# Macaron block: half feed-forward, linear attention, half feed-forward with group-quantised weights

A Trainium2 kernel in raw Bass, and a series of changes to it. Each change is traced through the code, then its result is given.

The kernel runs a half-weighted feed-forward, a ReLU linear attention and a second half-weighted feed-forward over 4 blocks of 4 token tiles, and keeps the residual stream in `xs`. The sync queue loads, transposes and stores by DMA; the tensor engine fills `gate_ps`, `up_ps`, `proj_ps` and `sum_ps`; the scalar and vector engines empty them; and gpsimd computes the inverse roots and loads weight pieces. Activations are split into a high and a low fp16 half, transposed by DMA and accumulated together. Each gate and up pair takes one number `j` and each projection one `use`, and counting semaphores such as `gate_used`, `up_used`, `proj_done` and `proj_used`, offset by `CREDIT` on the freeing side, order writers and readers of each bank. The first 32 pairs rotate through three banks per side, the third lying in `proj_ps`.

## The inputs

The reference program's inputs, by name, type and shape:

~~~text
L0_attn_x: float32 [4, 512, 512]
L0_attn_w_qkv: float32 [1536, 512]
L0_attn_w_proj: float32 [512, 512]
L0_attn_b_proj: float32 [512]
L0_ffn_w_gate_up: float32 [4096, 512]
L0_ffn_w_proj: float32 [512, 2048]
~~~

## The kernel

This version passes the check below. Parts that the changes do not touch are left out, as marked.

~~~python
from contextlib import ExitStack
import concourse.bass as bass
from concourse import mybir
F32, F16, BF16 = mybir.dt.float32, mybir.dt.float16, mybir.dt.bfloat16
U16, U32 = mybir.dt.uint16, mybir.dt.uint32
ALU, ACT, AX = mybir.AluOpType, mybir.ActivationFunctionType, mybir.AxisListType
P = 128
BLOCKS, TOK, D = 4, 512, 512
HID = 2048
TILES = TOK // P
DC = D // P
HC = HID // P
QH = HID // 512
PIECE = 1024
GU_PIECES, PIECES = 16, 24
PE_TURNED = 6
WARM = 32
UNITS = 16
HEAD = 32
HPG = P // HEAD
HEADS = DC * HPG
V_W = HEAD + 1
KV_W = HPG * V_W
V_TILE = HEADS * V_W
V_AT = TILES * D
Q_AT = V_AT + TILES * V_TILE
HALF_AT = Q_AT + DC * TOK
CREDIT = 2
XN, HN = 2.0 ** 11, 2.0 ** 10
GU_OUT = 1.0 / XN
FFN_OUT = 0.5 / HN
WA, QK = 2.0 ** 12, 2.0 ** 8
QKV_OUT = QK / (XN * WA)
EARLY = 8
LAYER = BLOCKS * TILES
FFN_TILES = 2 * LAYER
def pair(i, q):
    if i < EARLY:
        return q * EARLY + i
    return 4 * i + q + (10 * BLOCKS if i >= LAYER else 0)
def bank_free(j):
    return j if j < 4 * EARLY else j + 1
def gu_out(i):
    return -GU_OUT if TILES <= i < EARLY else GU_OUT
def att_pair(b):
    return 4 * LAYER + 10 * b
def square_no(i, q):
    return (q * EARLY + i if i < EARLY else 4 * i + q) + 1
def pairs_until(p):
    return ((2, 4, 6, 7))[p - 4] if 4 <= p < 8 else 0 if p < 4 else 8 + 5 * (p - 7) // 4 if p < PIECES else 4 * EARLY
NORM_STEP = 4,4,5,5
TURN_X1 = (9, 9, 10, 11)
def act_signs(p):
    return p < PE_TURNED
def norms(p):
    return [t for t in range(TILES) if NORM_STEP[t] == p]
def step_pairs(p, behind=0, before=None):
    first = max(0, pairs_until(p - 1) - (behind if before is None else before))
    last = max(0, pairs_until(p) - behind)
    return [divmod(j, EARLY) for j in range(first, last if p < PIECES else 4 * EARLY)]
BEHIND = {i: (i - 2,) for i in range(18, FFN_TILES)}
BEHIND.update({8: (4,), 9: (5,), 10: (6, 7), 11: (8,), 12: (9, 10), 13: (11,), 14: (12,), 15: (13,), 16: (), 17: ()})
def proj_uses():
    ffn, kv, att, at = {}, {}, {}, 0
    for i in range(4):
        ffn[i] = at
        at += 1
    for i in range(EARLY, LAYER):
        for k in BEHIND[i]:
            ffn[k] = at
# ... lines 71 to 93 left out
FFN_USE, KV_USE, ATT_USE = proj_uses()
def units_summed(i, q=None):
    first, count = {8: (0, 6), 9: (6, 6), 10: (12, 4)}.get(i, (0, 0))
    cuts = [first + count * k // QH for k in range(QH + 1)]
    return range(cuts[0], cuts[QH]) if q is None else range(cuts[q], cuts[q + 1])
def units_cut(i):
    return range(4 * (i - 12), 4 * (i - 12) + 4) if 12 <= i < LAYER else range(0)
class Steps:
    def __init__(self, engine, sem):
        self.engine, self.sem, self.n = engine, sem, 0
    def done(self, instruction):
        instruction.then_inc(self.sem, 1)
        self.n += 1
        self.engine.wait_ge(self.sem, self.n)
def macaron_kernel(nc, x_in, w_qkv, w_proj, b_proj, w_gate_up, w_down, out):
    ctx = ExitStack()
    def sb(name, shape, dt):
        return ctx.enter_context(nc.sbuf_tensor(name, shape, dt))
    def pb(name, shape, dt):
        return ctx.enter_context(nc.psum_tensor(name, shape, dt))
    def sem(name):
        return ctx.enter_context(nc.semaphore(name))
    with ctx:
# ... lines 117 to 153 left out
        def slot(i):
            return slots[:, (i % 8) * HID:(i % 8 + 1) * HID]
        def h_rows(i, q):
            return slot(i)[:, q * 512:(q + 1) * 512]
        def h_halves(i):
            rows = slot(i - 1).bitcast(F16) if i else xn[:, :, :, :].rearrange("p t r n -> p (t r n)")
            return rows.rearrange("p (r n) -> p r n", r=2)
        def h_turned(i):
            if i == 0:
                cols = att_w[:, 3 * HC * 256:4 * HC * 256]
            elif i == 1:
                cols = att_w[:, 0:HC * 256]
            else:
                cols = slot(i - 2).bitcast(F16)
            return cols.rearrange("p (r j q) -> p r j q", r=2, j=HC)
        def bank(ps, j):
            if j < 4 * EARLY and j % 3 == 2:
                return proj_ps[:, 0 if ps is gate_ps else 1, :]
            return ps[:, (j % 3 if j < 4 * EARLY else j) % 2, :]
        def silu_rows(j):
            if j < 4 * EARLY and j % 3 == 2:
                return o_buf[:, 1, :]
            return silu[:, (j % 3 if j < 4 * EARLY else j) % 2, :]
        def xT(m):
            return xT1 if m == 1 else xT0
        def k_tile(t):
            return slots[:, t * D:(t + 1) * D]
        def v_tile(t):
            return slots[:, V_AT + t * V_TILE:V_AT + (t + 1) * V_TILE].rearrange("p (h m) -> p h m", h=HEADS)
        def q_chunk(g):
            return slots[:, Q_AT + g * TOK:Q_AT + (g + 1) * TOK]
        def out_half(t):
            return slots[:, HALF_AT + t * 2 * KV_W:HALF_AT + (t + 1) * 2 * KV_W]
        oT = slot(4).bitcast(F16).rearrange("p (t r k q) -> p t r k q", t=TILES, r=2, k=DC)
        on = slot(6).bitcast(F16).rearrange("p (t r n) -> p t r n", t=TILES, r=2)
        def region(first, dt):
            return att_w[:, first:first + 1024].bitcast(dt)
        def w_raw(p):
            return slot(5 + p // 2)[:, PIECE * (p % 2):PIECE * (p % 2 + 1)]
        ident = slot(4)[:, PIECE:PIECE + P]
        w_row = (aw_raw[:, 0, :].bitcast(BF16), aw_raw[:, 1, :].bitcast(BF16),
                 aw_hl[:, :, :].rearrange("p r n -> p (r n)").bitcast(BF16), bias[:, :].bitcast(BF16))
        w_size = [region(1024 * i, BF16) for i in range(4)]
        w_scale = [region(1024 * i, BF16) for i in (4, 5, 6)]
        w_kept = [region(1024 * i, BF16) for i in (7, 8)]
        w_sign = [region(1024 * i, BF16) for i in (9, 15, 10, 11)]
        w_turn = [region(1024 * i, BF16) for i in (12, 13, 14)]
        gate_ps = pb("gate_ps", [P, 2, 512], F32)
        up_ps = pb("up_ps", [P, 2, 512], F32)
        proj_ps = pb("proj_ps", [P, 2, D], F32)
        sum_ps = pb("sum_ps", [P, PIECE], F32)
        x0_here = [sem(f"x0_here{t}") for t in range(TILES)]
        x_here = [sem(f"x_here{b}") for b in range(BLOCKS)]
        bias_here = sem("bias_here")
        first_here = [sem(f"first_here{p}") for p in range(PE_TURNED)]
        row_here = [sem(f"row_here{i}") for i in range(4)]
        wt_here = [sem(f"wt_here{i}") for i in range(3)]
        xT_here = [sem(f"xT_here{t}") for t in range(TILES)]
        hT_here = [sem(f"hT_here{r}") for r in range(2)]
        oT_here = [sem(f"oT_here{t}") for t in range(TILES)]
        aw_here = [sem(f"aw_here{i}") for i in range(2)]
        awT_here = [sem(f"awT_here{i}") for i in range(2)]
        out_stored = sem("out_stored")
        consts = sem("consts")
        blocks_set = sem("blocks_set")
        ident_zero = sem("ident_zero")
        ident_done = sem("ident_done")
# ... lines 221 to 266 left out
        proj_v = w_proj.rearrange("(u q) d -> u q d", q=P)
        def x_tile(b, t):
            return xs[:, TILES * D * b + t * D:TILES * D * b + (t + 1) * D]
        def weights_place(p):
# ... lines 271 to 276 left out
        def piece_source(p):
            if p < GU_PIECES:
                return gu_v[:, :, p, :]
            return down_v[(p - GU_PIECES) // 2][:, PIECE * (p % 2):PIECE * (p % 2 + 1)]
        def wait_sign(engine, p):
            by_act = sum(act_signs(k) for k in range(p + 1))
            if act_signs(p):
                engine.wait_ge(sign_done, by_act)
            else:
                engine.wait_ge(bits_done, p + 1 - by_act)
        block = ctx.enter_context(nc.Block())
        @block.sync
        def _(sp):
            def load_x(b):
                sp.dma_start(xs[:, TILES * D * b:TILES * D * (b + 1)].rearrange("p (t d) -> p t d", t=TILES),
                             x_v[b]).then_inc(x_here[b], 16)
# ... lines 293 to 309 left out
            def turn_h(i):
                if i:
                    for r in range(2):
                        sp.wait_ge(hT_here[r], 16 * i)
                if i == 0:
                    for t in range(TILES):
                        sp.wait_ge(xT_here[t], 32)
                    sp.wait_ge(size_done, PIECES)
                    for p in range(PIECES - 3, PIECES):
                        wait_sign(sp, p)
                    sp.wait_ge(wq_done, PIECES - 2)
                if i == 1:
                    sp.wait_ge(wq_done, PIECES)
                if i == LAYER:
                    for t in range(TILES):
                        sp.wait_ge(oT_here[t], 16 * BLOCKS)
                for r, done in enumerate((hi_done, lo_done)):
                    sp.wait_ge(done, 4 * i + 4)
                    sp.dma_start_transpose(h_turned(i)[:, r, :, :], h_halves(i)[:, r, :]).then_inc(hT_here[r], 16)
            def turn_output(b, t):
                sp.wait_ge(olo_done, TILES * b + t + 1)
                sp.wait_ge(proj_done, (ATT_USE[b - 1, t] if b else FFN_USE[14]) + 1)
                sp.dma_start_transpose(oT[:, t, :, :, :].rearrange("p r k q -> p (r k) q"),
                                       on[:, t, :, :].rearrange("p r n -> p (r n)")).then_inc(oT_here[t], 16)
            def load_unit(u):
                src = qkv_v[u] if u < 12 else proj_v[u - 12]
                sp.dma_start(aw_raw[:, u % 2, :], src).then_inc(aw_here[u % 2], 16)
            def turn_unit(u):
                sp.wait_ge(awlo_done, u + 1)
                sp.dma_start_transpose(att5[:, :, :, u, :].rearrange("p r k m -> p (r k) m"),
                                       aw_cut[u % 2].rearrange("p r n -> p (r n)")).then_inc(awT_here[u % 2], 16)
            def store(i):
                b, t = divmod(i - LAYER, TILES)
                sp.wait_ge(proj_used, FFN_USE[i] + 1 + CREDIT)
                sp.dma_start(out_v[b, t], x_tile(b, t)).then_inc(out_stored, 16)
            for t in range(2):
                sp.dma_start(x_tile(0, t), x_v[0][:, t]).then_inc(x0_here[t], 16)
            for t in range(TILES):
                turn_x(0, t)
# ... lines 349 to 357 left out
            turn_h(2)
            sp.wait_ge(up_done, 4 * EARLY)
            load_x(3)
            turn_x(2, 0)
# ... lines 362 to 369 left out
            for i in range(EARLY, LAYER):
                for u in units_cut(i):
# ... lines 372 to 376 left out
                    if u + 2 < UNITS:
                        load_unit(u + 2)
                if i > EARLY:
                    turn_h(i - 1)
                turn_x(i // TILES + 1, i % TILES)
            for b in range(BLOCKS):
                if b == 0:
                    turn_h(LAYER - 1)
                    for k in range(2):
                        sp.wait_ge(awT_here[k], 16 * UNITS // 2)
                    sp.dma_start(bias[:, :], b_proj.rearrange("(o n) -> o n", o=1).broadcast_to([P, D]))\
                      .then_inc(bias_here, 16)
                for t in range(TILES):
                    turn_x(5 + b, t)
                for t in range(TILES):
                    turn_output(b, t)
            for i in range(LAYER, FFN_TILES):
                if i > LAYER:
                    turn_h(i - 1)
                if i < LAYER + 3 * TILES:
                    turn_x((i - LAYER) // TILES + 9, i % TILES)
                if i >= LAYER + 3:
                    store(i - 3)
            turn_h(FFN_TILES - 1)
            for i in range(FFN_TILES - 3, FFN_TILES):
                store(i)
            sp.wait_ge(out_stored, 16 * LAYER)
        @block.gpsimd
        def _(pool):
            nc.gpsimd.memset(ident, 0.0).then_inc(ident_zero, 1)
            nc.gpsimd.memset(neg_half[:, :], -0.5).then_inc(consts, 1)
            pool.wait_ge(ident_zero, 1)
            nc.gpsimd.affine_select(out=ident, in_=ident, compare_op=ALU.not_equal, fill=1.0, base=0,
                                    pattern=[[-1, P]], channel_multiplier=1).then_inc(ident_done, 1)
            pool.wait_ge(consts, 1)
            def rstd(m, t):
                pool.wait_ge(ve_done, TILES * m + t + 1)
                nc.gpsimd.tensor_tensor(rs[:, t:t + 1], ve[:, t:t + 1], neg_half[:, :], ALU.pow).then_inc(rs_done, 1)
            def inverse(i):
                k = i % 8
                pool.wait_ge(ms_done, i + 1)
                nc.gpsimd.tensor_tensor(inv[:, k:k + 1], ms[:, k:k + 1], neg_half[:, :], ALU.pow).then_inc(inv_done, 1)
            def load_piece(p):
                if p >= PE_TURNED + 4:
                    pool.wait_ge(wt_here[(p - 4) % 3], 16 * ((p - 4 - PE_TURNED) // 3 + 1))
                rows, src = w_row[p % 4], piece_source(p)
                if p < GU_PIECES:
                    rows = rows.rearrange("p (s d) -> p s d", s=2)
                nc.gpsimd.dma_start(rows, src).then_inc(row_here[p % 4], 16)
            for t in range(TILES):
                rstd(0, t)
            pool.wait_ge(first_here[4], 16)
            load_piece(PE_TURNED)
            load_piece(PE_TURNED + 1)
            pool.wait_ge(x_here[1], 16)
            load_piece(PE_TURNED + 2)
            load_piece(PE_TURNED + 3)
            for t in range(TILES):
                rstd(1, t)
                if t:
                    load_piece(PE_TURNED + 3 + t)
            for p in range(PE_TURNED + 7, PIECES):
                load_piece(p)
            nc.gpsimd.memset(kv_rhs[:, :, :], 0.0).then_inc(kv_zeroed, 1)
            for i in range(EARLY):
                inverse(i)
                if 3 <= i < 7:
                    rstd(2, i - 3)
            for i in range(EARLY, LAYER):
                rstd(i // TILES + 1, i % TILES)
                if i == 11:
                    pool.wait_ge(gmax_done, 1)
                    nc.gpsimd.partition_all_reduce(gall[:, :], gmax[:, :], P, bass.bass_isa.ReduceOp.max)\
                      .then_inc(gall_done, 1)
                inverse(i)
            for m in range(5, 9):
                for t in range(TILES):
                    rstd(m, t)
            for i in range(LAYER, FFN_TILES):
                if i < LAYER + 3 * TILES:
                    rstd((i - LAYER) // TILES + 9, i % TILES)
                inverse(i)
        @block.scalar
        def _(act):
            act.sem_inc(gate_used, CREDIT)
            def x_high(m, t):
# ... lines 463 to 465 left out
                if m == 2 and t == 0:
                    for r in range(2):
                        act.wait_ge(hT_here[r], 16)
                if m == 1:
                    act.wait_ge(rs_done, TILES + t + 1)
# ... lines 471 to 474 left out
            def centred(t):
                act.wait_ge(ve_done, TILES + t + 1)
                act.wait_ge(xn_done, TILES + t - 1)
                nc.scalar.activation(lnx[:, t % 2, :], x_tile(1, t), ACT.Identity, scale=-1.0,
                                     bias=mv[:, 2 * t:2 * t + 1]).then_inc(lnx_done, 1)
            def silu_gate(i, q):
                j = pair(i, q)
                act.wait_ge(gate_done, j + 1)
                act.wait_ge(up_used, bank_free(j))
                nc.scalar.activation(silu_rows(j), bank(gate_ps, j), ACT.Silu, scale=gu_out(i))\
                  .then_inc(gate_used, 1)
            def square(i, q):
                j = pair(i, q)
                act.wait_ge(up_used, j + 1 + CREDIT)
                if j:
                    act.wait_ge(sq_done, square_no(i, q) - 1)
                if i == LAYER and q == 0:
                    act.wait_ge(olo_done, LAYER)
                nc.scalar.activation(junk, h_rows(i, q), ACT.Square, accum_out=ssq[:, i % 8, q:q + 1])\
                  .then_inc(sq_done, 1)
# ... lines 495 to 504 left out
            def load_first(p):
                nc.scalar.dma_start(w_raw(p).rearrange("p (s d) -> p s d", s=2), piece_source(p))\
                  .then_inc(first_here[p], 16)
# ... lines 508 to 514 left out
            def first_signs(p):
                if p >= 4:
                    act.wait_ge(wq_done, p - 3)
                for s in range(2):
                    last = nc.scalar.activation(w_sign[p % 4][:, 512 * s:512 * s + 512], proj_ps[:, s, :], ACT.Sign)
                last.then_inc(sign_done, 1)
# ... lines 521 to 527 left out
            def signs(p):
                if p < PE_TURNED:
                    first_signs(p)
                elif p < PIECES and act_signs(p):
                    act.wait_ge(wq_done, p - 3)
                    nc.scalar.activation(w_sign[p % 4], w_turn[p % 3], ACT.Sign).then_inc(sign_done, 1)
            def group_means(p):
                if p < PIECES:
                    act.wait_ge(sums_done, p + 1)
                    if p >= 3:
                        act.wait_ge(kept_done, p - 2)
                    nc.scalar.activation(w_scale[p % 3], sum_ps[:, :], ACT.Copy, scale=1.0 / 64).then_inc(s_done, 1)
# ... lines 540 to 542 left out
            for t in (2, 3):
                nc.scalar.dma_start(x_tile(0, t), x_v[0][:, t]).then_inc(x0_here[t], 16)
            for p in range(1, PE_TURNED):
                load_first(p)
# ... lines 547 to 597 left out
            def cut_high(u):
                act.wait_ge(aw_here[u % 2], 16 * (u // 2 + 1 + UNITS // 2))
                if u >= 2:
                    act.wait_ge(awT_here[u % 2], 16 * (u // 2))
                nc.scalar.activation(aw_cut[u % 2][:, 0, :], aw_raw[:, u % 2, :], ACT.Copy, scale=r_unit[:, u:u + 1])\
                  .then_inc(awhi_done, 1)
            def load_unit(u):
                if u >= 2:
                    act.wait_ge(abs_done, u - 1)
                src = qkv_v[u] if u < 12 else proj_v[u - 12]
                nc.scalar.dma_start(aw_raw[:, u % 2, :], src).then_inc(aw_here[u % 2], 16)
# ... lines 609 to 632 left out
            def output_high(b, t):
                act.wait_ge(up_used, att_pair(b) + 6 + t + 1 + CREDIT)
                if b:
                    act.wait_ge(oT_here[t], 16 * b)
                elif t == 0:
                    for r in range(2):
                        act.wait_ge(hT_here[r], 16 * LAYER)
                nc.scalar.activation(on[:, t, 0, :], o_buf[:, t % 2, :], ACT.Copy).then_inc(ohi_done, 1)
            for b in range(BLOCKS):
# ... lines 642 to 657 left out
                for t in range(TILES):
                    j = att_pair(b) + 6 + t
                    act.wait_ge(gate_done, j + 1)
                    if b:
                        act.wait_ge(olo_done, TILES * b)
                    nc.scalar.activation(out_half(t), gate_ps[:, j % 2, 0:2 * KV_W], ACT.Copy).then_inc(gate_used, 1)
                    if t:
                        output_high(b, t - 1)
# ... lines 666 to 671 left out
        def _(dve):
# ... lines 673 to 678 left out
            def ln_stats(m, t):
# ... lines 680 to 683 left out
                elif m < 8:
                    dve.wait_ge(proj_used, FFN_USE[4 * (m - 4) + t] + 1 + CREDIT)
                else:
                    dve.wait_ge(xb_done, 4 * (m - 8) + t + 1)
# ... lines 688 to 691 left out
            def ln_apply(m, t):
                dve.wait_ge(rs_done, TILES * m + t + 1)
                if TILES * m + t >= 2:
                    dve.wait_ge(xn_done, TILES * m + t - 1)
                nc.vector.tensor_scalar(lnx[:, t % 2, :], x_tile(m % 4, t), mv[:, 2 * t:2 * t + 1], rs[:, t:t + 1],
                                        ALU.subtract, ALU.mult).then_inc(lnx_done, 1)
            def x_low(m, t):
                dve.wait_ge(xhi_done, TILES * m + t + 1)
                if m == 1:
                    nc.vector.scalar_tensor_tensor(out=xn[:, t, 1, :], in0=lnx[:, t % 2, :], scalar=rs[:, t:t + 1],
                                                   in1=xn[:, t, 0, :], op0=ALU.mult, op1=ALU.subtract)\
                      .then_inc(xn_done, 1)
                    return
                nc.vector.tensor_tensor(xn[:, t, 1, :], lnx[:, t % 2, :], xn[:, t, 0, :], ALU.subtract)\
                  .then_inc(xn_done, 1)
            def hidden(i, q):
                j = pair(i, q)
                dve.wait_ge(up_done, j + 1)
                dve.wait_ge(gate_used, j + 1 + CREDIT)
                nc.vector.scalar_tensor_tensor(out=h_rows(i, q), in0=bank(up_ps, j), scalar=gu_out(i),
                                               in1=silu_rows(j), op0=ALU.mult, op1=ALU.mult).then_inc(up_used, 1)
            def mean_squares(i):
                k = i % 8
                dve.wait_ge(sq_done, square_no(i, 3))
                nc.vector.tensor_reduce(out=ss[:, k:k + 1], in_=ssq[:, k, :], axis=AX.X, op=ALU.add).then_inc(ss_done, 1)
                dve.wait_ge(ss_done, i + 1)
                nc.vector.tensor_scalar(ms[:, k:k + 1], ss[:, k:k + 1], HN ** -2.0 / HID, 1.1920929e-07 * HN ** -2.0,
                                        ALU.mult, ALU.add).then_inc(ms_done, 1)
            def h_low(i, q):
                dve.wait_ge(hi_done, 4 * i + q + 1)
                nc.vector.scalar_tensor_tensor(out=h_halves(i)[:, 1, q * 512:(q + 1) * 512], in0=h_rows(i, q),
                                               scalar=inv[:, i % 8:i % 8 + 1],
                                               in1=h_halves(i)[:, 0, q * 512:(q + 1) * 512], op0=ALU.mult,
                                               op1=ALU.subtract).then_inc(lo_done, 1)
            def ffn_out(i):
                use = FFN_USE[i]
                tile = x_tile(i // TILES % BLOCKS, i % TILES)
                dve.wait_ge(proj_done, use + 1)
                nc.vector.scalar_tensor_tensor(out=tile, in0=proj_ps[:, use % 2, :], scalar=FFN_OUT, in1=tile,
                                               op0=ALU.mult, op1=ALU.add).then_inc(proj_used, 1)
            def att_out(b, t):
                use = ATT_USE[b, t]
                tile = x_tile(b, t)
                dve.wait_ge(proj_done, use + 1)
                nc.vector.scalar_tensor_tensor(out=tile, in0=proj_ps[:, use % 2, :], scalar=y_scale[:, 0:1], in1=tile,
                                               op0=ALU.mult, op1=ALU.add).then_inc(proj_used, 1)
                dve.wait_ge(proj_used, use + 1 + CREDIT)
                nc.vector.tensor_tensor(tile, tile, bias[:, :], ALU.add).then_inc(xb_done, 1)
            def least_scale(p):
                if p < PIECES:
                    dve.wait_ge(s_done, p + 1)
                    nc.vector.tensor_scalar(w_scale[p % 3], w_scale[p % 3], 1e-8, None, ALU.max).then_inc(clip_done, 1)
            def difference(p):
                dve.wait_ge(clip_done, p + 1)
                nc.vector.tensor_tensor(w_scale[p % 3], w_scale[p % 3], w_size[p % 4], ALU.subtract)\
                  .then_inc(diff_done, 1)
            def over_half(p):
                dve.wait_ge(diff_done, p + 1)
                if p >= 2:
                    dve.wait_ge(wq_done, p - 1)
                nc.vector.tensor_tensor(w_kept[p % 2], w_size[p % 4], w_scale[p % 3], ALU.is_gt).then_inc(over_done, 1)
            def near(p):
                nc.vector.tensor_tensor(w_scale[p % 3], w_size[p % 4], w_scale[p % 3], ALU.add).then_inc(near_done, 1)
            def kept(p):
                dve.wait_ge(over_done, p + 1)
                dve.wait_ge(near_done, p + 1)
                nc.vector.tensor_tensor(w_kept[p % 2], w_kept[p % 2], w_scale[p % 3], ALU.mult).then_inc(kept_done, 1)
            def sign_bits(p):
                if p < PIECES and not act_signs(p):
                    dve.wait_ge(wt_here[p % 3], 16 * ((p - PE_TURNED) // 3 + 1))
                    dve.wait_ge(wq_done, p - 3)
                    nc.vector.tensor_scalar(w_sign[p % 4].bitcast(U16), w_turn[p % 3].bitcast(U16), 0x8000, None,
                                            ALU.bitwise_and).then_inc(bits_done, 1)
# ... lines 765 to 811 left out
                if n:
                    h_low((n + 1) // 2, 2 * (n - 1) % QH)
                    h_low((n + 1) // 2, 2 * (n - 1) % QH + 1)
                if n == 1:
                    mean_squares(2)
            mean_squares(3)
            for i in range(3, EARLY):
                if i + 1 < EARLY:
                    mean_squares(i + 1)
                if i < 7:
                    ln_stats(2, i - 3)
                for q in range(QH):
                    h_low(i, q)
                    if i < 7 and q == 1:
                        ln_apply(2, i - 3)
                if i < 7:
                    x_low(2, i - 3)
                if i >= 4:
                    ffn_out(i - 4)
            def largest_row_sums():
                dve.wait_ge(abs_done, UNITS)
                nc.vector.tensor_reduce(out=gmax[:, 0:1], in_=rowsum[:, 0:12], axis=AX.X, op=ALU.max)
                nc.vector.tensor_reduce(out=gmax[:, 1:2], in_=rowsum[:, 12:16], axis=AX.X, op=ALU.max)\
                  .then_inc(gmax_done, 1)
            def attention_scales():
                dve.wait_ge(gall_done, 1)
                step.done(nc.vector.tensor_scalar(gall[:, :], gall[:, :], 2.0 ** -40, None, ALU.max))
                step.done(nc.vector.tensor_scalar(gexp[:, :].bitcast(U32), gall[:, :].bitcast(U32), 0x7F800000,
                                                  None, ALU.bitwise_and))
                step.done(nc.vector.tensor_scalar(grec[:, :].bitcast(U32), gexp[:, :].bitcast(U32), 0x7F800000,
                                                  None, ALU.bitwise_xor))
                nc.vector.tensor_scalar(r_unit[:, 0:12], grec[:, 0:1].broadcast_to([P, 12]), WA, None, ALU.mult)
                nc.vector.tensor_scalar(r_unit[:, 12:16], grec[:, 1:2].broadcast_to([P, 4]), WA, None, ALU.mult)
                nc.vector.tensor_scalar(den_eps[:, :], grec[:, 0:1], grec[:, 0:1], 1e-15 * QK * QK,
                                        ALU.mult, ALU.mult)
                nc.vector.tensor_scalar(y_scale[:, :], gexp[:, 0:1], gexp[:, 1:2], 0.25 / (QK * WA),
                                        ALU.mult, ALU.mult).then_inc(scales_done, 1)
                dve.wait_ge(scales_done, 1)
            def ffn_tile(i, m):
                for q in range(QH):
                    hidden(i, q)
                    if q == 0 and m is not None:
                        ln_stats(m, i % TILES)
                    if i > EARLY and i != LAYER:
                        h_low(i - 1, q)
                    if q == 1 and m is not None:
                        ln_apply(m, i % TILES)
                    if q == 2 and m is not None:
                        x_low(m, i % TILES)
                    if 12 <= i < LAYER:
# ... lines 862 to 865 left out
                        nc.vector.scalar_tensor_tensor(out=aw_cut[u % 2][:, 1, :], in0=aw_raw[:, u % 2, :],
                                                       scalar=r_unit[:, u:u + 1], in1=aw_cut[u % 2][:, 0, :],
                                                       op0=ALU.mult, op1=ALU.subtract).then_inc(awlo_done, 1)
                mean_squares(i)
                for k in BEHIND[i]:
# ... lines 871 to 875 left out
            def output_low(b, t):
                dve.wait_ge(ohi_done, TILES * b + t + 1)
                nc.vector.tensor_tensor(on[:, t, 1, :], o_buf[:, t % 2, :], on[:, t, 0, :], ALU.subtract)\
                  .then_inc(olo_done, 1)
            def attention_output(b, t):
                j = att_pair(b) + 6 + t
                if b or t:
                    dve.wait_ge(up_used, (j if t else att_pair(b)) + CREDIT)
                dve.wait_ge(up_done, j + 1)
                halves = (out_half(t).rearrange("p (h m) -> p h m", h=2 * HPG),
                          up_ps[:, j % 2, 0:2 * KV_W].rearrange("p (h m) -> p h m", h=2 * HPG))
                dve.wait_ge(gate_used, j + 1 + CREDIT)
                for s in range(2):
                    last = nc.vector.tensor_scalar(den[:, 8 * s:8 * s + 8], halves[s][:, :, HEAD], den_eps[:, 0:1],
# ... lines 890 to 892 left out
                if b or t >= 2:
                    dve.wait_ge(olo_done, TILES * b + max(t - 1, 0))
                for s in range(2):
                    last = nc.vector.tensor_tensor(
# ... lines 897 to 899 left out
                        .broadcast_to([P, 2 * HPG, HEAD]), ALU.mult)
                last.then_inc(up_used, 1)
                if t:
                    output_low(b, t - 1)
            for b in range(BLOCKS):
                for u in range(6):
# ... lines 906 to 911 left out
                    if u == 5:
                        if b == 0:
                            dve.wait_ge(kv_zeroed, 1)
                        dve.wait_ge(proj_done, KV_USE[b] + 2)
                        for e in range(HPG):
                            rows = slice(e * HEAD, e * HEAD + HEAD)
                            last = nc.vector.tensor_copy(
                                kv_rhs[rows, :, e * V_W:e * V_W + V_W].rearrange("p (c g) m -> p c g m", c=2),
                                proj_ps[rows, :, 0:2 * V_W].rearrange("p c (g m) -> p c g m", g=2))
                        last.then_inc(proj_used, 2)
                    dve.wait_ge(up_done, att_pair(b) + u + 1)
                    if u < 2:
                        nc.vector.tensor_scalar(k_tile(2 * u + 1), up_ps[:, u % 2, :], QKV_OUT, 0.0, ALU.mult, ALU.max)\
                          .then_inc(up_used, 1)
                    elif u < 4:
                        if b == 0:
                            for c in (2 * (u - 2), 2 * (u - 2) + 1):
                                nc.vector.memset(v_tile(c)[:, :, HEAD:V_W], 1.0).then_inc(ones_placed, 1)
                        nc.vector.tensor_scalar(v_tile(2 * (u - 2) + 1)[:, :, 0:HEAD],
                                                up_ps[:, u % 2, :].rearrange("p (h m) -> p h m", h=HEADS), QKV_OUT,
                                                None, ALU.mult).then_inc(up_used, 1)
                    else:
                        nc.vector.tensor_scalar(q_chunk(2 * (u - 4) + 1), up_ps[:, u % 2, :], QKV_OUT, 0.0, ALU.mult,
                                                ALU.max).then_inc(up_used, 1)
                    if 1 <= u <= TILES:
                        x_low(5 + b, u - 1)
                if b == 0:
                    ffn_out(14)
                    attention_output(0, 0)
                    attention_output(0, 1)
                    ffn_out(15)
                    attention_output(0, 2)
                    attention_output(0, 3)
                else:
                    if b == 1:
                        dve.wait_ge(bias_here, 16)
                    for t in range(TILES):
                        att_out(b - 1, t)
                        attention_output(b, t)
                output_low(b, TILES - 1)
            for i in range(LAYER, FFN_TILES):
                ffn_tile(i, (i - LAYER) // TILES + 9 if i < LAYER + 3 * TILES else None)
                if i == LAYER:
                    for t in range(TILES):
                        att_out(BLOCKS - 1, t)
            for q in range(QH):
                h_low(FFN_TILES - 1, q)
            ffn_out(FFN_TILES - 2)
            ffn_out(FFN_TILES - 1)
        @block.tensor
        def _(pe):
            def group_sums(p):
                if p < PIECES:
                    pe.wait_ge(size_done, p + 1)
                    if p:
                        pe.wait_ge(s_done, p)
                    for half in range(2):
                        mm = nc.tensor.matmul(sum_ps[:, 512 * half:512 * half + 512], group_ones[:, :],
                                              w_size[p % 4][:, 512 * half:512 * half + 512], start=True, stop=True)
                    mm.then_inc(sums_done, 1)
            def gate_up(i, q, first=0, width=512):
                j, m, t = pair(i, q), i // TILES + (4 if i >= LAYER else 0), i % TILES
                last = first + width == 512
                if j == 2:
                    pe.wait_ge(sign_done, PE_TURNED)
                for ps, done, used, at in ((gate_ps, gate_done, gate_used, 0), (up_ps, up_done, up_used, HID)):
                    pe.wait_ge(used, bank_free(j))
                    c = at + q * 512 + first
                    for k in range(DC):
                        for r in range(2):
                            mm = nc.tensor.matmul(bank(ps, j)[:, first:first + width], xT(m)[:, t, r, k, :],
                                                  gu_w[:, k, c:c + width], start=(k + r == 0),
                                                  stop=(k == DC - 1 and r == 1))
                    if last:
                        mm.then_inc(done, 1)
            def project(i):
                use = FFN_USE[i]
                pe.wait_ge(proj_used, use + 1)
                if i < 2:
                    pe.wait_ge(up_used, 4 * EARLY + CREDIT)
                for r in range(2):
                    pe.wait_ge(hT_here[r], 16 * (i + 1))
                    for j in range(HC):
                        mm = nc.tensor.matmul(proj_ps[:, use % 2, :], h_turned(i)[:, r, j, :], down_w[:, j, :],
                                              start=(r + j == 0), stop=(r == 1 and j == HC - 1))
                mm.then_inc(proj_done, 1)
            def project_attention(b, t):
                use = ATT_USE[b, t]
                pe.wait_ge(proj_used, use + 1)
                pe.wait_ge(oT_here[t], 16 * (b + 1))
                terms = [(k, r, s) for k in range(DC) for r, s in ((0, 0), (0, 1), (1, 0))]
                for m, (k, r, s) in enumerate(terms):
                    mm = nc.tensor.matmul(proj_ps[:, use % 2, :], oT[:, t, r, k, :],
                                          att5[:, s, k, 12:16, :].rearrange("p u m -> p (u m)"), start=(m == 0),
                                          stop=(m == len(terms) - 1))
                mm.then_inc(proj_done, 1)
            def attention_output(b, t):
                if t == 0:
                    pe.wait_ge(proj_used, KV_USE[b] + 2 + CREDIT)
                    pe.wait_ge(gate_used, att_pair(b) + 6 + CREDIT)
                    pe.wait_ge(up_used, att_pair(b) + 6 + CREDIT)
                j = att_pair(b) + 6 + t
                for ps, done, used, g0 in ((gate_ps, gate_done, gate_used, 0), (up_ps, up_done, up_used, 2)):
                    pe.wait_ge(used, j + 1)
                    for g in (g0, g0 + 1):
                        c = (g - g0) * KV_W
                        mm = nc.tensor.matmul(ps[:, j % 2, c:c + KV_W], q_chunk(g)[:, t * P:(t + 1) * P],
                                              kv_rhs[:, g, :], start=True, stop=True)
                    mm.then_inc(done, 1)
            def turn_first(p):
                pe.wait_ge(first_here[p], 16)
                if p:
                    pe.wait_ge(sign_done, p)
                for s in range(2):
                    for k in range(DC):
                        c = 512 * s + P * k
                        mm = nc.tensor.transpose(proj_ps[:, s, P * k:P * k + P], w_raw(p)[:, c:c + P], ident)
                    mm.then_inc(turned_done, 1)
            pe.wait_ge(blocks_set, 2)
            for n in range(WARM):
# ... lines 1032 to 1071 left out
            def qkv(b, u):
                for ps, done, used, side in ((gate_ps, gate_done, gate_used, 0), (up_ps, up_done, up_used, 1)):
# ... lines 1074 to 1078 left out
                    for m, (k, r, s) in enumerate(terms):
# ... lines 1080 to 1085 left out
                        mm = nc.tensor.matmul(dst, lhs, rhs, start=(m == 0), stop=(m == len(terms) - 1))
                    mm.then_inc(done, 1)
            def keys_values(b):
                pe.wait_ge(gate_used, att_pair(b) + 4 + CREDIT)
                pe.wait_ge(up_used, att_pair(b) + 4 + CREDIT)
                pe.wait_ge(ones_placed, TILES)
                for half in range(2):
                    pe.wait_ge(proj_used, KV_USE[b] + half + 1)
                    for g in (2 * half, 2 * half + 1):
                        c = (g - 2 * half) * V_W
                        for t in range(TILES):
                            for e in range(HPG):
                                at = g * P + e * HEAD
                                mm = nc.tensor.matmul(proj_ps[e * HEAD:e * HEAD + HEAD, half, c:c + V_W],
                                                      k_tile(t)[:, at:at + HEAD], v_tile(t)[:, HPG * g + e, :],
                                                      start=(t == 0), stop=(t == TILES - 1))
                    mm.then_inc(proj_done, 1)
            for b in range(BLOCKS):
                for u in range(5):
                    qkv(b, u)
                keys_values(b)
                qkv(b, 5)
                if b == 0:
                    project(14)
                    attention_output(0, 0)
                    attention_output(0, 1)
                    project(15)
                    attention_output(0, 2)
                    attention_output(0, 3)
                else:
                    for t in range(TILES):
                        project_attention(b - 1, t)
                        attention_output(b, t)
            for i in range(LAYER, FFN_TILES):
                pe.wait_ge(xT_here[i % TILES], 16 * (i // TILES + 5))
                for q in range(QH):
                    gate_up(i, q)
                if i == LAYER:
                    for t in range(TILES):
                        project_attention(BLOCKS - 1, t)
                for k in BEHIND[i]:
                    project(k)
            project(FFN_TILES - 2)
            project(FFN_TILES - 1)
_INS = ['L0_attn_x', 'L0_attn_w_qkv', 'L0_attn_w_proj', 'L0_attn_b_proj', 'L0_ffn_w_gate_up', 'L0_ffn_w_proj']
def kernel(**inputs):
    import numpy as _np
    import concourse.bacc as _bacc
    from concourse import mybir as _mybir
    from concourse.bass_utils import run_bass_kernel_spmd as _run
    nc = _bacc.Bacc("TRN2", target_bir_lowering=False, num_devices=1, dynamic_dma_scratch_size=8192)
    arrays, args = {}, []
    for name in _INS:
        a = _np.ascontiguousarray(inputs[name])
        arrays[f"in_{name}_dram"] = a
        args.append(nc.dram_tensor(f"in_{name}_dram", a.shape, _mybir.dt.from_np(a.dtype), kind="ExternalInput").ap())
    out = nc.dram_tensor("out_0_dram", (BLOCKS, TOK, D), _mybir.dt.float32, kind="ExternalOutput").ap()
    macaron_kernel(nc, *args, out)
    r = _run(nc, [arrays], core_ids=[0])
    return r.results[0]["out_0_dram"]
~~~

## The check

Each version is built for the chip and then run in the instruction-level simulator with its race detector on. The run must end, and the outputs must be finite and agree with the reference within bounds. A version can fail by a data race (a PSUM bank conflict among them), a semaphore race, a deadlock, NaN or inf, wrong values, a read of memory that it has not written, or a refusal by the build. The simulator fills memory that was never written with NaN and refuses most reads of bytes that still belong to an earlier tile.

## Change 1, to the kernel above

~~~diff
--- before.py
+++ after.py
@@ -40,6 +40,7 @@
     return 4 * i + q + (10 * BLOCKS if i >= LAYER else 0)
 def bank_free(j):
     return j if j < 4 * EARLY else j + 1
+LAST_THIRD = max(j for j in range(4 * EARLY) if j % 3 == 2)
 def gu_out(i):
     return -GU_OUT if TILES <= i < EARLY else GU_OUT
 def att_pair(b):
@@ -398,9 +399,14 @@
                 if i >= LAYER + 3:
                     store(i - 3)
             turn_h(FFN_TILES - 1)
-            for i in range(FFN_TILES - 3, FFN_TILES):
+            for i in range(FFN_TILES - 3, FFN_TILES - 1):
                 store(i)
-            sp.wait_ge(out_stored, 16 * LAYER)
+            for s in range(2):
+                cols = slice(256 * s, 256 * s + 256)
+                sp.wait_ge(proj_used, FFN_USE[FFN_TILES - 1] + 1 + s + CREDIT)
+                sp.dma_start(out_v[BLOCKS - 1, TILES - 1][:, cols], x_tile(BLOCKS - 1, TILES - 1)[:, cols])\
+                  .then_inc(out_stored, 16)
+            sp.wait_ge(out_stored, 16 * (LAYER + 1))
         @block.gpsimd
         def _(pool):
             nc.gpsimd.memset(ident, 0.0).then_inc(ident_zero, 1)
@@ -729,6 +735,13 @@
                 dve.wait_ge(proj_done, use + 1)
                 nc.vector.scalar_tensor_tensor(out=tile, in0=proj_ps[:, use % 2, :], scalar=FFN_OUT, in1=tile,
                                                op0=ALU.mult, op1=ALU.add).then_inc(proj_used, 1)
+            def ffn_out_last():
+                use, tile = FFN_USE[FFN_TILES - 1], x_tile(BLOCKS - 1, TILES - 1)
+                for s in range(2):
+                    cols = slice(256 * s, 256 * s + 256)
+                    dve.wait_ge(proj_done, use + 1 + s)
+                    nc.vector.scalar_tensor_tensor(out=tile[:, cols], in0=proj_ps[:, use % 2, cols], scalar=FFN_OUT,
+                                                   in1=tile[:, cols], op0=ALU.mult, op1=ALU.add).then_inc(proj_used, 1)
             def att_out(b, t):
                 use = ATT_USE[b, t]
                 tile = x_tile(b, t)
@@ -957,7 +970,7 @@
             for q in range(QH):
                 h_low(FFN_TILES - 1, q)
             ffn_out(FFN_TILES - 2)
-            ffn_out(FFN_TILES - 1)
+            ffn_out_last()
         @block.tensor
         def _(pe):
             def group_sums(p):
@@ -988,13 +1001,25 @@
                 use = FFN_USE[i]
                 pe.wait_ge(proj_used, use + 1)
                 if i < 2:
-                    pe.wait_ge(up_used, 4 * EARLY + CREDIT)
+                    pe.wait_ge(up_used, LAST_THIRD + 1 + CREDIT)
                 for r in range(2):
                     pe.wait_ge(hT_here[r], 16 * (i + 1))
                     for j in range(HC):
                         mm = nc.tensor.matmul(proj_ps[:, use % 2, :], h_turned(i)[:, r, j, :], down_w[:, j, :],
                                               start=(r + j == 0), stop=(r == 1 and j == HC - 1))
                 mm.then_inc(proj_done, 1)
+            def project_last():
+                use = FFN_USE[FFN_TILES - 1]
+                pe.wait_ge(proj_used, use + 1)
+                for s in range(2):
+                    for r in range(2):
+                        pe.wait_ge(hT_here[r], 16 * FFN_TILES)
+                        for j in range(HC):
+                            mm = nc.tensor.matmul(proj_ps[:, use % 2, 256 * s:256 * s + 256],
+                                                  h_turned(FFN_TILES - 1)[:, r, j, :],
+                                                  down_w[:, j, 256 * s:256 * s + 256],
+                                                  start=(r + j == 0), stop=(r == 1 and j == HC - 1))
+                    mm.then_inc(proj_done, 1)
             def project_attention(b, t):
                 use = ATT_USE[b, t]
                 pe.wait_ge(proj_used, use + 1)
@@ -1126,7 +1151,7 @@
                 for k in BEHIND[i]:
                     project(k)
             project(FFN_TILES - 2)
-            project(FFN_TILES - 1)
+            project_last()
 _INS = ['L0_attn_x', 'L0_attn_w_qkv', 'L0_attn_w_proj', 'L0_attn_b_proj', 'L0_ffn_w_gate_up', 'L0_ffn_w_proj']
 def kernel(**inputs):
     import numpy as _np
~~~

The last tile's down projection, its residual add and its store are each split into two column halves, and `project` for the first two tiles waits for a lower `up_used` count. Two things are to be checked: whether `ffn_out_last` never reads a `proj_ps` bank while `project_last` writes it, and whether every reader of `proj_ps` in the early pairs is finished at `LAST_THIRD + 1 + CREDIT`.

`proj_ps` is `[P, 2, D]` in fp32 with `D` = 512, so `proj_ps[:, use % 2, :]` is 2048 bytes per partition, one whole bank. `project_last` writes columns 0 to 255, raises `proj_done` to `use + 1` and goes straight on, since its `hT_here[r]` counts are already met. It issues 2 × 16 more matmuls into columns 256 to 511 of that bank. `ffn_out_last` waits for `use + 1` only and reads columns 0 to 255. Nothing holds the tensor engine during that read. The Trainium skill, "PSUM — Partial Sum Buffer", counts a collision by bank and quadrant, disjoint columns included, so the read meets those writes.

`LAST_THIRD` is 29, and `bank` sends a pair below 32 to `proj_ps` only when `j % 3 == 2`. `hidden` for pair 29 waits for `gate_used` 32, so the silu read is over, and its own read raises `up_used` to 29 + 1 + 2 = 32. Pairs 30 and 31 lie in `gate_ps` and `up_ps`. That place holds; the unordered access to the shared bank remains a data race.

Verdict: it fails with a data race.

Result: the version failed with a data race.

~~~text
PsumBankConflict: PSUM bank conflict (core 0): DVE READ(proj_ps) and the earlier PE WRITE(proj_ps) both use PSUM bank 5, partitions 0-31, and nothing orders them: the earlier instruction is PE instruction #4404 and engine DVE is only synchronized with PE instructions through #4384. Two engines may not access one 2048-byte PSUM bank within the same 32-partition quadrant at the same time, reads included and whether or not their bytes overlap (here partitions 0-127 on PE and 0-127 on DVE): the bank is one single-ported RAM per partition and the hardware does not arbitrate. On trn2 the NEFF runs to completion and NRT reports TRAINIUM_NC_ERROR_TYPE_PSUM_COLLISION (NRT_EXEC_COMPLETED_WITH_ERR, code 1004), a colliding read can return corrupted data and a colliding Activation or DVE write is mostly dropped; measured for every pairing of a PE write, an Activation read or write and a DVE read or write in one block, clean across quadrants and across banks. Order the two with a semaphore wait, or put them on different banks. (neuron-cc's scheduler fences such pairs, in a pass concourse does not run; Tile serializes the accesses to each PSUM bank.)
[cut]
~~~

## Change 2, to the kernel above

~~~diff
--- before.py
+++ after.py
@@ -40,6 +40,7 @@
     return 4 * i + q + (10 * BLOCKS if i >= LAYER else 0)
 def bank_free(j):
     return j if j < 4 * EARLY else j + 1
+LAST_THIRD = max(j for j in range(4 * EARLY) if j % 3 == 2)
 def gu_out(i):
     return -GU_OUT if TILES <= i < EARLY else GU_OUT
 def att_pair(b):
@@ -202,6 +203,8 @@
         up_ps = pb("up_ps", [P, 2, 512], F32)
         proj_ps = pb("proj_ps", [P, 2, D], F32)
         sum_ps = pb("sum_ps", [P, PIECE], F32)
+        def last_half(s):
+            return (proj_ps[:, FFN_USE[FFN_TILES - 1] % 2, 0:256], gate_ps[:, 0, 0:256])[s]
         x0_here = [sem(f"x0_here{t}") for t in range(TILES)]
         x_here = [sem(f"x_here{b}") for b in range(BLOCKS)]
         bias_here = sem("bias_here")
@@ -729,6 +732,13 @@
                 dve.wait_ge(proj_done, use + 1)
                 nc.vector.scalar_tensor_tensor(out=tile, in0=proj_ps[:, use % 2, :], scalar=FFN_OUT, in1=tile,
                                                op0=ALU.mult, op1=ALU.add).then_inc(proj_used, 1)
+            def ffn_out_last():
+                use, tile = FFN_USE[FFN_TILES - 1], x_tile(BLOCKS - 1, TILES - 1)
+                for s in range(2):
+                    cols = slice(256 * s, 256 * s + 256)
+                    dve.wait_ge(proj_done, use + 1 + s)
+                    nc.vector.scalar_tensor_tensor(out=tile[:, cols], in0=last_half(s), scalar=FFN_OUT,
+                                                   in1=tile[:, cols], op0=ALU.mult, op1=ALU.add).then_inc(proj_used, 1)
             def att_out(b, t):
                 use = ATT_USE[b, t]
                 tile = x_tile(b, t)
@@ -824,10 +834,10 @@
                     h_low(i, q)
                     if i < 7 and q == 1:
                         ln_apply(2, i - 3)
+                    if i >= 4 and q == 1:
+                        ffn_out(i - 4)
                 if i < 7:
                     x_low(2, i - 3)
-                if i >= 4:
-                    ffn_out(i - 4)
             def largest_row_sums():
                 dve.wait_ge(abs_done, UNITS)
                 nc.vector.tensor_reduce(out=gmax[:, 0:1], in_=rowsum[:, 0:12], axis=AX.X, op=ALU.max)
@@ -957,7 +967,7 @@
             for q in range(QH):
                 h_low(FFN_TILES - 1, q)
             ffn_out(FFN_TILES - 2)
-            ffn_out(FFN_TILES - 1)
+            ffn_out_last()
         @block.tensor
         def _(pe):
             def group_sums(p):
@@ -988,13 +998,25 @@
                 use = FFN_USE[i]
                 pe.wait_ge(proj_used, use + 1)
                 if i < 2:
-                    pe.wait_ge(up_used, 4 * EARLY + CREDIT)
+                    pe.wait_ge(up_used, LAST_THIRD + 1 + CREDIT)
                 for r in range(2):
                     pe.wait_ge(hT_here[r], 16 * (i + 1))
                     for j in range(HC):
                         mm = nc.tensor.matmul(proj_ps[:, use % 2, :], h_turned(i)[:, r, j, :], down_w[:, j, :],
                                               start=(r + j == 0), stop=(r == 1 and j == HC - 1))
                 mm.then_inc(proj_done, 1)
+            def project_last():
+                use = FFN_USE[FFN_TILES - 1]
+                pe.wait_ge(proj_used, use + 1)
+                for s in range(2):
+                    for r in range(2):
+                        pe.wait_ge(hT_here[r], 16 * FFN_TILES)
+                        for j in range(HC):
+                            mm = nc.tensor.matmul(last_half(s),
+                                                  h_turned(FFN_TILES - 1)[:, r, j, :],
+                                                  down_w[:, j, 256 * s:256 * s + 256],
+                                                  start=(r + j == 0), stop=(r == 1 and j == HC - 1))
+                    mm.then_inc(proj_done, 1)
             def project_attention(b, t):
                 use = ATT_USE[b, t]
                 pe.wait_ge(proj_used, use + 1)
@@ -1126,7 +1148,7 @@
                 for k in BEHIND[i]:
                     project(k)
             project(FFN_TILES - 2)
-            project(FFN_TILES - 1)
+            project_last()
 _INS = ['L0_attn_x', 'L0_attn_w_qkv', 'L0_attn_w_proj', 'L0_attn_b_proj', 'L0_ffn_w_gate_up', 'L0_ffn_w_proj']
 def kernel(**inputs):
     import numpy as _np
~~~

The last tile's projection and residual add are split in two, the second half in `gate_ps`; an early `ffn_out` moves forward and the `up_used` wait in `project` is lowered. Two things are to be checked: whether the last `gate_ps` bank 0 reads finish before `project_last` writes there, and whether `store(FFN_TILES - 1)` waits on `proj_used` for both halves of its tile.

`pair(31, q)` gives 164 to 167, and `bank` puts even numbers in `gate_ps` bank 0, so its last reader is `silu_gate` for pair 166. `hidden` for pair 167 waits for `gate_used` 167 + 1 + 2 = 170, after that read. The `h_low` calls of tile 31 follow on the vector queue and bring `lo_done` to 128, which `turn_h(31)` needs before it raises `hT_here[1]` to 512. `project_last` has waited for that count before its second half, so its writes to bank 0 are ordered.

`ffn_out_last` raises `proj_used` twice: to `use + 1 + CREDIT` after columns 0 to 255, and one higher after columns 256 to 511. `store(FFN_TILES - 1)` is unchanged and waits for `FFN_USE[i] + 1 + CREDIT`, the first of these. It then starts a DMA that reads all 512 columns of `x_tile(b, t)`. The second add waits only for `proj_done` at `use + 2` and writes columns 256 to 511 in place. Neither side waits for the other: a data race on `xs`.

Verdict: it fails with a data race.

Result: the version failed with a data race.

~~~text
RaceCondition: Single-core race (core 0)
WRITE(xs) without proper synchronization with prior op READ(xs) that updates out_stored to 256, but this WRITE only waited on out_stored >= 208. The prior op is SDMA packets on HWDGE queue of SP (qSPDynamicHW) engines 0,1,2,3,4,5,6,7,8,9,10,11,12,13,14,15 (#198 on engine 0).
Prior Instruction I-594 :  SP DMACopy wait:S[proj_used]>=58 out=[dt.float32@out_0_dram_set+983040:[[512, 128], [1, 512]]] in=[dt.float32@xs_set+7680:[[8192, 128], [1, 512]]] queue=qSPDynamicHW mode=Copy oob_is_err=True cce_op=AluOpType.bypass single_packet=False ant_dge_precooked=True  update:S[out_stored]+=16
[cut]
~~~

## Change 3, to the kernel above

This one passes the check and is taken as given; a later change starts from it.

~~~diff
--- before.py
+++ after.py
@@ -995,6 +995,18 @@
                         mm = nc.tensor.matmul(proj_ps[:, use % 2, :], h_turned(i)[:, r, j, :], down_w[:, j, :],
                                               start=(r + j == 0), stop=(r == 1 and j == HC - 1))
                 mm.then_inc(proj_done, 1)
+            def project_last():
+                use = FFN_USE[FFN_TILES - 1]
+                pe.wait_ge(proj_used, use + 1)
+                for s in range(2):
+                    for r in range(2):
+                        pe.wait_ge(hT_here[r], 16 * FFN_TILES)
+                        for j in range(HC):
+                            mm = nc.tensor.matmul(proj_ps[:, use % 2, 256 * s:256 * s + 256],
+                                                  h_turned(FFN_TILES - 1)[:, r, j, :],
+                                                  down_w[:, j, 256 * s:256 * s + 256],
+                                                  start=(r + j == 0), stop=(r == 1 and j == HC - 1))
+                    mm.then_inc(proj_done, 1)
             def project_attention(b, t):
                 use = ATT_USE[b, t]
                 pe.wait_ge(proj_used, use + 1)
~~~

## Change 4, on top of change 3

~~~diff
--- before.py
+++ after.py
@@ -40,6 +40,7 @@
     return 4 * i + q + (10 * BLOCKS if i >= LAYER else 0)
 def bank_free(j):
     return j if j < 4 * EARLY else j + 1
+LAST_THIRD = max(j for j in range(4 * EARLY) if j % 3 == 2)
 def gu_out(i):
     return -GU_OUT if TILES <= i < EARLY else GU_OUT
 def att_pair(b):
@@ -202,6 +203,8 @@
         up_ps = pb("up_ps", [P, 2, 512], F32)
         proj_ps = pb("proj_ps", [P, 2, D], F32)
         sum_ps = pb("sum_ps", [P, PIECE], F32)
+        def last_half(s):
+            return (proj_ps[:, FFN_USE[FFN_TILES - 1] % 2, 0:256], gate_ps[:, 0, 0:256])[s]
         x0_here = [sem(f"x0_here{t}") for t in range(TILES)]
         x_here = [sem(f"x_here{b}") for b in range(BLOCKS)]
         bias_here = sem("bias_here")
@@ -398,9 +401,14 @@
                 if i >= LAYER + 3:
                     store(i - 3)
             turn_h(FFN_TILES - 1)
-            for i in range(FFN_TILES - 3, FFN_TILES):
+            for i in range(FFN_TILES - 3, FFN_TILES - 1):
                 store(i)
-            sp.wait_ge(out_stored, 16 * LAYER)
+            for s in range(2):
+                cols = slice(256 * s, 256 * s + 256)
+                sp.wait_ge(proj_used, FFN_USE[FFN_TILES - 1] + 1 + s + CREDIT)
+                sp.dma_start(out_v[BLOCKS - 1, TILES - 1][:, cols], x_tile(BLOCKS - 1, TILES - 1)[:, cols])\
+                  .then_inc(out_stored, 16)
+            sp.wait_ge(out_stored, 16 * (LAYER + 1))
         @block.gpsimd
         def _(pool):
             nc.gpsimd.memset(ident, 0.0).then_inc(ident_zero, 1)
@@ -729,6 +737,13 @@
                 dve.wait_ge(proj_done, use + 1)
                 nc.vector.scalar_tensor_tensor(out=tile, in0=proj_ps[:, use % 2, :], scalar=FFN_OUT, in1=tile,
                                                op0=ALU.mult, op1=ALU.add).then_inc(proj_used, 1)
+            def ffn_out_last():
+                use, tile = FFN_USE[FFN_TILES - 1], x_tile(BLOCKS - 1, TILES - 1)
+                for s in range(2):
+                    cols = slice(256 * s, 256 * s + 256)
+                    dve.wait_ge(proj_done, use + 1 + s)
+                    nc.vector.scalar_tensor_tensor(out=tile[:, cols], in0=last_half(s), scalar=FFN_OUT,
+                                                   in1=tile[:, cols], op0=ALU.mult, op1=ALU.add).then_inc(proj_used, 1)
             def att_out(b, t):
                 use = ATT_USE[b, t]
                 tile = x_tile(b, t)
@@ -957,7 +972,7 @@
             for q in range(QH):
                 h_low(FFN_TILES - 1, q)
             ffn_out(FFN_TILES - 2)
-            ffn_out(FFN_TILES - 1)
+            ffn_out_last()
         @block.tensor
         def _(pe):
             def group_sums(p):
@@ -988,7 +1003,7 @@
                 use = FFN_USE[i]
                 pe.wait_ge(proj_used, use + 1)
                 if i < 2:
-                    pe.wait_ge(up_used, 4 * EARLY + CREDIT)
+                    pe.wait_ge(up_used, LAST_THIRD + 1 + CREDIT)
                 for r in range(2):
                     pe.wait_ge(hT_here[r], 16 * (i + 1))
                     for j in range(HC):
@@ -1002,7 +1017,7 @@
                     for r in range(2):
                         pe.wait_ge(hT_here[r], 16 * FFN_TILES)
                         for j in range(HC):
-                            mm = nc.tensor.matmul(proj_ps[:, use % 2, 256 * s:256 * s + 256],
+                            mm = nc.tensor.matmul(last_half(s),
                                                   h_turned(FFN_TILES - 1)[:, r, j, :],
                                                   down_w[:, j, 256 * s:256 * s + 256],
                                                   start=(r + j == 0), stop=(r == 1 and j == HC - 1))
@@ -1138,7 +1153,7 @@
                 for k in BEHIND[i]:
                     project(k)
             project(FFN_TILES - 2)
-            project(FFN_TILES - 1)
+            project_last()
 _INS = ['L0_attn_x', 'L0_attn_w_qkv', 'L0_attn_w_proj', 'L0_attn_b_proj', 'L0_ffn_w_gate_up', 'L0_ffn_w_proj']
 def kernel(**inputs):
     import numpy as _np
~~~

The last tile is projected, added and stored in two column halves, the second accumulated in `gate_ps`, and `project` for the first two tiles waits for a lower `up_used` count. Two things are to be checked: whether all earlier reads of `gate_ps` bank 0 are complete before `project_last` writes it, and whether each half's store waits for the `proj_used` count that its own add raises.

Tile 31 has pairs 164 to 167, and the even ones use `gate_ps` bank 0, last read by `silu_gate` for pair 166. Before `hidden` for pair 167 the vector engine waits for `gate_used` 170, which is `CREDIT` plus 168 pairs. Only then come the `h_low` calls that bring `lo_done` to 128, then `turn_h(31)`, then `hT_here[1]` at 512, which `project_last` waits for in its first half. The second half therefore writes bank 0 after every read, and the first add reads a different bank, in `proj_ps`.

The half stores wait for `use + 1 + CREDIT` and `use + 2 + CREDIT`, the counts that the two adds raise, and each moves only its own 256 columns. Whole stores cover tiles 16 to 30, so 15 + 2 DMAs give 17 × 16 = `16 * (LAYER + 1)`.

`LAST_THIRD` is 29. `hidden` for pair 29 waits for `gate_used` 32, finishes the last early read of `proj_ps` and raises `up_used` to 32, the lowered wait. Pairs 30 and 31 use `gate_ps` and `up_ps`.

Verdict: it passes the check.

Result: the version passed the check.

## Change 5, on top of change 4

~~~diff
--- before.py
+++ after.py
@@ -742,7 +742,7 @@
                 for s in range(2):
                     cols = slice(256 * s, 256 * s + 256)
                     dve.wait_ge(proj_done, use + 1 + s)
-                    nc.vector.scalar_tensor_tensor(out=tile[:, cols], in0=last_half(s), scalar=FFN_OUT,
+                    nc.vector.scalar_tensor_tensor(out=tile[:, cols], in0=proj_ps[:, use % 2, cols], scalar=FFN_OUT,
                                                    in1=tile[:, cols], op0=ALU.mult, op1=ALU.add).then_inc(proj_used, 1)
             def att_out(b, t):
                 use = ATT_USE[b, t]
~~~

In `ffn_out_last` the input of each half's residual add becomes the matching columns of `proj_ps` in place of `last_half(s)`. Two things are to be checked: whether the columns read for each half are the ones `project_last` wrote for that half, and whether the tensor engine writes nothing in that `proj_ps` bank while `ffn_out_last` reads it.

In the version it starts from, `project_last` writes through `last_half(s)`: `proj_ps[:, FFN_USE[FFN_TILES - 1] % 2, 0:256]` for `s` = 0 and `gate_ps[:, 0, 0:256]` for `s` = 1. The add now reads `proj_ps[:, use % 2, cols]`. For `s` = 0 that is the same place. For `s` = 1 it is columns 256 to 511 of the `proj_ps` bank, which `project_last` never writes.

The tensor engine ends with `project(29)` from `BEHIND[31]`, `project(FFN_TILES - 2)` and `project_last()`. Two uses back in the same bank is tile 29, whose full 512 columns were written there. The Trainium skill, "PSUM — Partial Sum Buffer", states that a starting matmul clears the bank's written bits and not its data, so tile 29's columns stay readable.

At the second place, the matmuls for `s` = 1 go to `gate_ps` bank 0, and those for `s` = 0 finished before `proj_done` reached `use + 1`. No write meets either read. The accesses are ordered, yet the last tile's upper 256 columns receive another tile's projection: finite but wrong values.

Verdict: it gives wrong values.

Result: the version gave wrong values.

~~~text
output 0 (4, 512, 512): relative error 6.472e-02 (under 2e-2 is asked for); farthest at (3, 436, 350): -0.7624417543411255 for -2.413672924041748
~~~
